# A change to a kernel

A Trainium2 kernel in Tile. Each change is traced through the code before it is run; then its result is given, and at the end why.

## The inputs

The reference program's inputs, by name, type and shape:

~~~text
x: float32 [3125, 256]
src: int32 [53125]
dst: int32 [53125]
edge_type_200: int32 [53125]
edge_weight: float32 [53125]
L0_gnn_Ws: float32 [4, 256, 64]
L0_gnn_bs: float32 [4, 64]
L0_gnn_aw: float32 [4, 129]
L0_gnn_ab: float32 [4]
L0_ffn_gate_w: float32 [256, 16]
L0_ffn_gate_b: float32 [16]
L0_ffn_w1: float32 [16, 256, 512]
L0_ffn_w2: float32 [16, 256, 512]
L0_ffn_w3: float32 [16, 512, 256]
L1_gnn_rel_emb: float32 [200, 256]
L1_gnn_weight_neighbor: float32 [256, 256]
L1_gnn_a: float32 [768, 1]
L1_gnn_W3: float32 [768, 768]
L1_gnn_loop_weight: float32 [256, 256]
L1_gnn_evolve_loop_weight: float32 [256, 256]
L1_ffn_attention_mask: float32 [8, 1, 1, 256]
L1_ffn_wr: float32 [256, 1]
L1_ffn_br: float32 [1]
L1_ffn_w1: float32 [256, 1024]
L1_ffn_b1: float32 [1024]
L1_ffn_w2: float32 [1024, 256]
L1_ffn_b2: float32 [256]
~~~

## The kernel

This version passes the check below. Parts that the changes do not touch are left out, as marked.

~~~python
from collections import deque
from contextlib import ExitStack, contextmanager
import concourse.bass as bass
import concourse.tile as tile
from concourse import mybir
from concourse.bass import ds
from concourse._compat import with_exitstack
from concourse.masks import make_identity
F32 = mybir.dt.float32
BF16 = mybir.dt.bfloat16
F16 = mybir.dt.float16
I32 = mybir.dt.int32
AF = mybir.ActivationFunctionType
OP = mybir.AluOpType
AX = mybir.AxisListType
ENG = mybir.EngineType
P = 128
EPS = 1e-5
class _Kernel:
    def __init__(self, ctx, tc, a, out):
        self.ctx, self.tc, self.nc, self.a, self.out = ctx, tc, tc.nc, a, out
        self.N, self.D = a["x"].shape
# ... lines 23 to 45 left out
        self.main = ctx.enter_context(tc.tile_pool(name="main", bufs=1))
        self.work = ctx.enter_context(tc.tile_pool(name="work", bufs=2))
        self.dram = ctx.enter_context(
            tc.tile_pool(name="dram", bufs=1, space=bass.MemoryType.DRAM)
        )
    @contextmanager
    def banks(self, **tags):
        with self.tc.tile_pool(name="psum", bufs=1, space=bass.MemoryType.PSUM) as pool:
            self.psum, self.tags = pool, tags
            yield
    def ps(self, tag, name, shape=(P, 512), dt=F32):
        return self.psum.tile(list(shape), dt, tag=tag, name=name, bufs=self.tags[tag])
    def ps_a(self, name):
        return self.ps("A", name, (P, 1024))
    def ps_b(self, name):
        return self.ps("B", name)
    def row_bcast(self, dst, src, n, offset=0):
        ap = bass.AP(tensor=src.tensor, offset=src.offset + offset, ap=[[0, P], [1, n]])
        self.nc.sync.dma_start(dst, ap)
    def load_values(self, row, engine, most):
        loads, values = self.nc.values_load_multi_w_load_instructions(
            row, engines=[engine], min_val=0, max_val=most,
            skip_runtime_bounds_check_because="the row is clamped", bass_reorder=False,
        )
        for ins in loads:
            self.tc.keep_in_program_order(ins)
        return values
    def constants(self):
        nc, c = self.nc, self.main
        self.ident = c.tile([P, P], F32, name="ident")
        make_identity(nc, self.ident)
        self.ones = c.tile([P, P], F32, name="ones")
        nc.vector.memset(self.ones, 1.0)
        self.before = c.tile([P, P], F32, name="before")
# ... lines 80 to 83 left out
        self.eps = c.tile([P, 1], F32, name="eps")
        nc.vector.memset(self.eps, EPS)
        assert self.EC <= 512 and self.MT <= 512 and self.half <= 2048
        nums = self.tc.tile_pool(name="nums", bufs=1)
        with nums as pool:
            iota_i = pool.tile([P, 512], I32, name="iota_i")
            nc.gpsimd.iota(iota_i, pattern=[[1, 512]], base=0, channel_multiplier=0)
            self.iota = c.tile([P, 512], F32, name="iota")
            nc.vector.tensor_copy(self.iota, iota_i)
        part_i = self.work.tile([P, 1], I32, name="part_i", bufs=1)
        nc.gpsimd.iota(part_i, pattern=[[1, 1]], base=0, channel_multiplier=1)
        self.pcols = c.tile([P, 3], F32, name="pcols")
# ... lines 96 to 98 left out
        self.norow = c.tile([P, 1], F32, name="norow")
# ... lines 100 to 103 left out
    def load_x(self):
        nc, NT = self.nc, self.NT
        self.x = self.main.tile([P, NT, self.D], F32, name="x")
        full = self.N // P
        nc.gpsimd.memset(self.x[:, NT - 1, :], 0.0)
        xr = self.a["x"][0 : full * P, :].rearrange("(t p) d -> p t d", p=P)
        for t in range(0, full, 6):
            e = min(full, t + 6)
            nc.sync.dma_start(self.x[:, t:e, :], xr[:, t:e, :])
        if full < NT:
            nc.sync.dma_start(self.x[: self.N - full * P, NT - 1, :], self.a["x"][full * P :, :])
    def layer_norm(self, name):
        xn = self.normed(name)
        self.norm_tiles(xn, 0, self.NT)
        return xn
    def normed(self, name):
        return self.main.tile([P, self.NT, self.D], F32, tag="xn", name=name)
    def norm_tiles(self, xn, t0, t1):
        nc = self.nc
        mv = self.work.tile([P, self.NT, 2], F32, name="ln_mv", bufs=2)
        for t in range(t0, t1):
            st = self.work.tile([P, 6], F32, name="ln_st", bufs=4)
            nc.vector.bn_stats(st, self.x[:, t, :])
            nc.vector.bn_aggr(mv[:, t, :], st)
        rs = self.work.tile([P, self.NT], F32, name="ln_rs", bufs=2)
# ... lines 129 to 135 left out
    def norm_pieces(self, xn, t0, t1):
        nc = self.nc
        n = t1 - t0
        mv = self.work.tile([P, self.NT, 2], F32, name="ln_mv", bufs=2)
        for t in range(t0, t1):
            st = self.work.tile([P, 6], F32, name="ln_st", bufs=4)
# ... lines 142 to 145 left out
        rs = self.work.tile([P, self.NT], F32, name="ln_rs", bufs=2)
# ... lines 147 to 155 left out
    def transposed(self, src, n, name, evac=None, pool=None):
        nc, c = self.nc, n // P
        pt = self.ps_b(f"ps_{name}")
        for i in range(c):
            nc.tensor.transpose(pt[:, i * P : (i + 1) * P], src[:, i * P : (i + 1) * P], self.ident)
        dst = (pool or self.work).tile([P, c, P], F32, tag=f"T{c}", name=name, bufs=3)
        (evac or nc.scalar.copy)(dst.rearrange("p c q -> p (c q)"), pt[:, :n])
        return dst
    def ranked(self, pool, key, nb, cols, tiles, name):
        nc = self.nc
        cum = pool.tile([P, nb, cols], F32, name=f"{name}_cum")
        cnt = pool.tile([P, nb], F32, name=f"{name}_cnt")
# ... lines 168 to 176 left out
        n_i = pool.tile([P, nb], I32, name=f"{name}_ni")
        nc.vector.tensor_scalar(n_i, ps2[:, :nb], float(P - 1), None, op0=OP.add)
        nc.vector.tensor_scalar(n_i, n_i, 7, None, op0=OP.logical_shift_right)
        n_f = pool.tile([P, nb], F32, name=f"{name}_nf")
        nc.vector.tensor_copy(n_f, n_i)
        end = pool.tile([P, nb], F32, name=f"{name}_end")
# ... lines 183 to 185 left out
        base = pool.tile([P, nb], F32, name=f"{name}_base")
# ... lines 187 to 193 left out
        bk = pool.tile([1, tiles], F32, name=f"{name}_bk")
# ... lines 195 to 202 left out
        rows, rest = divmod(self.E, EC)
# ... lines 204 to 215 left out
    def sort_constants(self, c):
        nc, EC, NT = self.nc, self.EC, self.NT
        NS, C, NK = self.NS, self.SC, self.NK
        def row(name, pattern, n, dt, base=0, mult=0):
            i = rows.tile([P, n], I32, tag="row_i", name=f"{name}_i", bufs=1)
            nc.gpsimd.iota(i, pattern=pattern, base=base, channel_multiplier=mult)
            t = c.tile([P, n], dt, name=name)
            nc.vector.tensor_copy(t, i)
            return t
        J, KC = self.SJ, NK // self.CH
        with self.tc.tile_pool(name="rows", bufs=1) as rows:
# ... lines 227 to 231 left out
        self.room = c.tile([P, NT], F32, name="room")
# ... lines 233 to 236 left out
        def starts(name, n, step):
            t = c.tile([P, n], F32, name=name)
            nc.gpsimd.memset(t, 1.0)
            nc.gpsimd.memset(t.rearrange("p (a b) -> p a b", b=step)[:, :, 0:1], 0.0)
            return t
# ... lines 242 to 244 left out
        self.before_h = c.tile([P, P], BF16, name="before_h")
        nc.vector.tensor_copy(self.before_h, self.before)
        self.ones_h = c.tile([P, P], BF16, name="ones_h")
        nc.vector.memset(self.ones_h, 1.0)
        self.ident_h = self.main.tile([P, P], F16, name="ident_h")
        nc.vector.tensor_copy(self.ident_h, self.ident)
    def edge_table(self, name, V):
        nc, CH, n = self.nc, self.CH, self.MT + self.OT
        trash = self.NS * P * (self.NK // CH)
        tab = self.dram.tile([n * P // CH + trash, CH * V], F16, name=f"{name}_tab")
        with self.tc.tile_pool(name=f"{name}_init", bufs=1) as pool:
            z = pool.tile([P, P * V], F16, name=f"{name}_z")
            nc.gpsimd.memset(z, 0.0)
            rows = tab[: n * P // CH, :].rearrange("(k a) c -> k (a c)", a=P // CH)
            for k in range(0, n, P):
                m = min(P, n - k)
                nc.sync.dma_start(rows[k : k + m, :], z[:m, :])
        return tab
    def zero_sums(self, name, W):
        nc = self.nc
        sums = self.dram.tile([self.NT, P, W], F32, name=name)
        with self.tc.tile_pool(name=f"{name}_init", bufs=1) as pool:
            z = pool.tile([P, 5, W], F32, name=f"{name}_z")
            nc.gpsimd.memset(z, 0.0)
            for b in range(0, self.NT, 5):
                n = min(5, self.NT - b)
                nc.sync.dma_start(sums[b : b + n].rearrange("b p w -> p b w"), z[:, :n, :])
        return sums
    def sort_edges(self, pool, rp, name, seg, other, value, bits, tab, help, roomy):
        nc, tc, EC, NT, MT, OT = self.nc, self.tc, self.EC, self.NT, self.MT, self.OT
        NS, C, NK, CH, J = self.NS, self.SC, self.NK, self.CH, self.SJ
        KC, PT = NK // CH, P // CH
        assert CH == 8 and PT == 16
        V = tab.shape[1] // CH
        st = {}
        def tl(shape, dt, nm, at=rp, **kw):
            return at.tile(shape, dt, name=f"{name}_{nm}", **kw)
        def tmp(dt, nm="tmp"):
            return rp.tile([P, EC], dt, tag="row", name=f"{name}_{nm}", bufs=16 if roomy else 7)
# ... lines 284 to 334 left out
            def small(nm, k=n, dt=F32):
                return tl([P, k], dt, nm)
            def bs(t):
                return t.rearrange("p (b s) -> p b s", s=NS)
            def sb(t):
                return t.rearrange("p (s b) -> p s b", b=NT)
# ... lines 341 to 471 left out
        def move(s, mp):
            pp, kp, dig, to = st["pp"], st["kp"], st["dig"], st["to"]
            ps = self.ps_b(f"{name}_mv")
            for j0 in range(0, C, J):
# ... lines 476 to 487 left out
                nc.vector.tensor_tensor(
                    rec, hk[:, :, None, :].to_broadcast([P, NK, V, J]),
                    dig[:, None, :, t0 : t0 + J].to_broadcast([P, NK, V, J]), op=OP.mult,
                )
                for j in range(J):
# ... lines 493 to 509 left out
        def load():
            nb, m = self.KB, MT // self.KB
            st["idx"] = self.main.tile([P, MT], I32, tag="idx", name=f"{name}_idx")
            st["row"] = self.main.tile([P, MT], F32, tag="row", name=f"{name}_row")
            st["val"] = self.main.tile([P, MT], F32, tag="val", name=f"{name}_val")
            wide = [
                self.dram.tile([MT // 2, 2 * P + 8], BF16, name=f"{name}_w{i}")
                for i in range(1 + (not bits))
            ]
            with tc.tile_pool(name=f"{name}_back", bufs=1) as bp:
                tk = bp.tile([P, nb, P, V], F16, name=f"{name}_tk")
                rows = tab[: MT * PT, :].rearrange("(k a) (e v) -> k (a e) v", a=PT, v=V)
                for i in range(nb):
                    ld = nc.sync.dma_start(tk[:m, i], rows[i * m : (i + 1) * m])
                    for s in sent:
                        tc.add_manual_dep(
# ... lines 526 to 531 left out
                def turned(v):
                    pt = self.ps("B", f"{name}_pt", (P, 1024), F16)
                    for i in range(nb):
                        nc.tensor.transpose(
                            pt[:, i * P : i * P + m], tk[:m, i, :, v], self.ident_h[:m, :m]
                        )
                    return pt[:, : nb * P].rearrange("p (i k) -> p i k", k=P)[:, :, :m]
                def kept(t):
                    return t.rearrange("p (i k) -> p i k", k=m)
                nc.vector.tensor_scalar(
                    kept(st["idx"]), turned(0), float(self.half), None, op0=OP.add
                )
                nc.vector.tensor_scalar(kept(st["row"]), turned(1), -1.0, None, op0=OP.add)
                for i, w in enumerate(wide):
                    wb = bp.tile([P, nb, P + 8], BF16, name=f"{name}_wb{i}")
# ... lines 547 to 551 left out
                if bits:
                    d = [bp.tile([P, MT], I32, name=f"{name}_d{v}") for v in range(3)]
# ... lines 554 to 560 left out
        st["more"] = self.main.tile([1, 1], I32, tag="more", name=f"{name}_more")
        st["buckets"] = self.dram.tile([4 * P, 1], I32, name=f"{name}_buckets")
        st["tab"], st["V"] = tab, V
        def ranking():
            yield from load_in()
            yield from places()
        return ranking(), [lambda mp, s=s: move(s, mp) for s in range(NS)], load
    def join_bits(self, out, d):
        nc = self.nc
        nc.vector.scalar_tensor_tensor(
            d[0], d[1], 11, d[0], op0=OP.logical_shift_left, op1=OP.bitwise_or
        )
        nc.vector.scalar_tensor_tensor(
            out, d[2], 22, d[0], op0=OP.logical_shift_left, op1=OP.bitwise_or
        )
    def parts(self, dst, src, tmp):
        nc = self.nc
        nc.vector.tensor_copy(dst[0], src)
        nc.vector.tensor_sub(tmp, src, dst[0])
        nc.vector.tensor_copy(dst[1], tmp)
        nc.vector.tensor_sub(tmp, tmp, dst[1])
        nc.vector.tensor_copy(dst[2], tmp)
    def edges_beyond(self, name, st, table, width, near, W, message, sums):
        nc, tc, V, nv = self.nc, self.tc, st["V"], near.shape[2]
        PT = P // self.CH
        more = nc.values_load(
# ... lines 587 to 592 left out
        with tc.If(more > 0):
            with tc.tile_pool(name=f"{name}_far", bufs=1) as pool:
                def tl(nm, shape, dt=F32):
                    return pool.tile([P] + shape, dt, name=f"{name}_{nm}")
                acc = tl("acc", [self.NB, W])
                nc.vector.memset(acc, 0.0)
                with tc.For_i(0, more) as k:
                    rec = tl("rec", [V], F16)
                    nc.sync.dma_start(rec, recs[ds(k, 1)].rearrange("o p v -> p (o v)"))
                    bk = pool.tile([1, 1], I32, name=f"{name}_b")
                    nc.sync.dma_start(bk, st["buckets"][ds(k, 1), :])
                    b = self.load_values(bk[0:1, 0:1], ENG.DVE, self.NB - 1)[0]
                    idx, row, val = tl("i", [1], I32), tl("r", [1]), tl("v", [1])
                    nc.vector.tensor_scalar(idx, rec[:, 0:1], float(self.half), None, op0=OP.add)
                    nc.vector.tensor_scalar(row, rec[:, 1:2], -1.0, None, op0=OP.add)
                    if V == 5:
                        d = tl("d", [3], I32)
# ... lines 610 to 617 left out
                    )
                    oh = tl("oh", [P])
                    nc.vector.tensor_scalar(oh, self.iota[:, :P], row, None, op0=OP.is_equal)
                    pt = self.ps_b("ps_far")
                    nc.tensor.transpose(pt[:, :P], oh, self.ident)
                    oht = tl("oht", [P])
                    nc.vector.tensor_copy(oht, pt[:, :P])
                    mine = tl("mine", [1, nv])
                    nc.vector.tensor_copy(mine, near[:, ds(b, 1), :])
                    pn = self.ps_b("ps_far")
                    nc.tensor.matmul(pn[:, :nv], oht, mine[:, 0, :], start=True, stop=True)
                    msg = message(pool, rows, pn[:, :nv], val, oh)
                    pm = self.ps_b("ps_far")
                    nc.tensor.matmul(pm[:, :W], oh, msg, start=True, stop=True)
                    nc.vector.tensor_tensor(
                        acc[:, ds(b, 1), :], acc[:, ds(b, 1), :], pm[:, None, :W], op=OP.add
                    )
                nc.sync.dma_start(sums.rearrange("b p w -> p b w"), acc[:, : self.NT, :])
    def edge_groups(self):
        out = []
        for b, n in enumerate(self.tiles):
            for j in range(0, n, self.GRP):
                m = min(self.GRP, n - j)
                assert m % 2 == 0
                out.append((b, self.first[b] + j, m, j == 0, j + m == n))
        return out
    def edges(
        self, pool, st, table, width, into, near, others, messages, W, sums, finish,
        fill=(), prepare=None,
    ):
        nc, tc, G = self.nc, self.tc, self.GRP
        nv = near.shape[3]
        hold = self.ps("hold", "ps_hold")
        numbers = hold[:, :256]
        nc.vector.tensor_copy(numbers, self.iota[:, :256])
        self.numbers, self.weights_ps = numbers, hold[:, 256:]
        groups = self.edge_groups()
        wide, live, more, bank, closers = {}, {}, {}, {}, []
        self.queue = deque([fill] if fill else [])
        def piece(most):
            while self.queue and most > 0:
                cost = next(self.queue[0], None)
                if cost is None:
                    self.queue.popleft()
                else:
                    most -= cost
        def spread(g):
            b, k, n, head = groups[g][:4]
            wide[g] = []
            for i, w in enumerate(st["wide"]):
                t = pool.tile([P, G // 2, 2 * P + 8], BF16, name=f"wide{i}", bufs=3)
                src = w[k // 2 : (k + n) // 2, :].rearrange("(o k) r -> o (k r)", o=1)
                nc.sync.dma_start(
                    t[:, : n // 2, :].rearrange("p k r -> p (k r)"),
                    src.to_broadcast([P, n // 2 * (2 * P + 8)]),
                )
                wide[g].append(t[:, : n // 2, : 2 * P])
            if head:
                more[b] = pool.tile([P, W], F32, name="more")
                nc.sync.dma_start(more[b], sums[b])
        def gather(g):
            k, n = groups[g][1:3]
            rows = pool.tile([P, G, into], F32, name="rows", bufs=self.rows_bufs)
            for j in range(n):
                nc.gpsimd.indirect_dma_start(
                    out=rows[:, j, :width], out_offset=None, in_=table,
                    in_offset=bass.IndirectOffsetOnAxis(
                        ap=st["idx"][:, k + j : k + j + 1], axis=0
                    ),
                )
            return rows
        def hots(g):
            b, k, n = groups[g][:3]
            sh = [P, n, P]
            made = []
            for i, (at, _) in enumerate([(self.pcol1, None)] + others):
                t = pool.tile([P, G // 2, 2 * P], BF16, name=f"hot{i}", bufs=2)
                nc.vector.tensor_scalar(
                    t[:, : n // 2, :], wide[g][min(i, 1)], at, None, op0=OP.is_equal
                )
                made.append(t)
            del wide[g]
            oh = pool.tile([P, G, P], F32, name="oh", bufs=self.oh_bufs)
            nc.vector.tensor_tensor(
                oh[:, :n, :], numbers[:, None, :P].to_broadcast(sh),
                st["row"][:, k : k + n, None].to_broadcast(sh), op=OP.is_equal,
            )
            pe = self.ps("near", "ps_near")
            picks = [near[:, b]] + [v for _, v in others]
            for j in range(n):
                for i, (t, v) in enumerate(zip(made, picks)):
                    nc.tensor.matmul(
                        pe[:, j * 3 * nv : (j + 1) * 3 * nv],
                        t[:, j // 2, j % 2 * P : (j % 2 + 1) * P],
                        v.rearrange("p q v -> p (q v)"),
                        start=(i == 0), stop=(i == len(picks) - 1),
                    )
            return oh, pe
        def message(g):
            b, k, n, head, last = groups[g]
            rows, oh, pe = live.pop(g)
            own = pool.tile([P, G, nv], F32, name="near", bufs=3)
            nc.vector.tensor_reduce(
                own[:, :n, :],
                pe[:, : n * 3 * nv].rearrange("p (j q v) -> p j v q", q=3, v=nv), AX.X, OP.add,
            )
            oh, msg = messages(k, n, rows, own, oh)
            if head:
                bank[b] = self.ps("sums", "ps_sums")
            for j in range(n):
                nc.tensor.matmul(
                    bank[b][:, :W], oh[:, j, :], msg[:, j, :],
                    start=(head and j == 0), stop=(last and j == n - 1),
                )
        def close(b):
            acc = pool.tile([P, W], F32, name="acc")
            nc.vector.tensor_add(acc, bank.pop(b)[:, :W], more.pop(b))
            yield from finish(b, acc)
        def go_on():
            for c in list(closers):
                if next(c, self) is self:
                    closers.remove(c)
# ... lines 740 to 761 left out
    def heads_features(self):
        nc, a, NT, D = self.nc, self.a, self.NT, self.D
        H, _, O = a["L0_gnn_Ws"].shape
        self.H, self.O = H, O
        HO, C = H * O, D // P
# ... lines 767 to 769 left out
        aw = small.tile([P, H, awl], F32, name="aw")
        self.row_bcast(aw.rearrange("p h o -> p (h o)"), a["L0_gnn_aw"], H * awl)
        self.aw = aw
        self.ab = small.tile([P, H], F32, name="ab")
        self.row_bcast(self.ab, a["L0_gnn_ab"], H)
        self.table0 = self.dram.tile([self.NP, self.W0], F32, name="table0")
        self.near0 = self.main.tile([P, self.NB, H], F32, name="near0")
        nc.vector.memset(self.near0, 0.0)
        with self.tc.tile_pool(name="feat", bufs=2) as pool:
            w = pool.tile([P, C, HO + 2 * H], F32, name="w_feat", bufs=1)
            bias = pool.tile([P, HO + 2 * H], F32, name="b_feat", bufs=1)
            self.row_bcast(bias[:, :HO], a["L0_gnn_bs"], HO)
            for c in range(C):
                nc.sync.dma_start(
# ... lines 784 to 786 left out
            tmp = pool.tile([P, H, O], F32, name="w_tmp")
            for dst in [w[:, c, :] for c in range(C)] + [bias]:
                for i, lo in enumerate((O, 0)):
                    nc.vector.tensor_mul(
# ... lines 791 to 797 left out
            for t0 in range(0, NT, 5):
                f = pool.tile([P, 5, HO + 2 * H], F32, name="f0")
                n = min(5, NT - t0)
                for t in range(t0, t0 + n):
                    xt = self.transposed(xn[:, t, :], D, "x_t")
                    pf = self.ps_b("ps_f0")
                    for c in range(C):
# ... lines 805 to 807 left out
                        )
                    nc.vector.tensor_add(f[:, t - t0, :], pf[:, : HO + 2 * H], bias)
                nc.vector.tensor_copy(self.near0[:, t0 : t0 + n, :], f[:, :n, HO + H :])
                nc.sync.dma_start(t0v[:, t0 : t0 + n, :], f[:, :n, : self.W0])
    def heads_edges(self, st, fill, done):
        nc, NT, H, O, G, MT = self.nc, self.NT, self.H, self.O, self.GRP, self.MT
        HO, W = H * O, self.W0
        def own_part(own, val, ap):
            for h in range(H):
                nc.vector.tensor_scalar(
                    ap(own, h), val, self.aw[:, h, 2 * O : 2 * O + 1],
                    self.ab[:, h : h + 1], op0=OP.mult, op1=OP.add,
                )
        def far(pool, rows, near, val, oh):
            s = pool.tile([P, H], F32, name="far_s0")
            own_part(s, val, lambda t, h: t[:, h : h + 1])
            nc.vector.tensor_add(s, s, near)
            nc.vector.tensor_add(s, s, rows[:, HO:])
            nc.vector.tensor_scalar(s, s, -1.0 / 20.0, 0.0, op0=OP.mult, op1=OP.min)
            msg = pool.tile([P, W], F32, name="far_m0")
            nc.scalar.activation(msg[:, HO:], s, AF.Exp)
            nc.vector.tensor_tensor(
                msg[:, :HO].rearrange("p (h o) -> p h o", o=O),
                rows[:, :HO].rearrange("p (h o) -> p h o", o=O),
                msg[:, HO:, None].to_broadcast([P, H, O]), op=OP.mult,
            )
            return msg
        self.edges_beyond("s0", st, self.table0, W, self.near0, W, far, self.sums0)
        with self.tc.tile_pool(name="edge0", bufs=2) as pool:
            near = pool.tile([P, NT, 3, H], BF16, name="near0p", bufs=1)
            tmp = pool.tile([P, NT, H], F32, name="near0t", bufs=1)
            self.parts([near[:, :, q, :] for q in range(3)], self.near0[:, :NT, :], tmp)
            own = pool.tile([P, MT, H], F32, name="own", bufs=1)
            own_part(own, st["val"], lambda t, h: t[:, :, h])
            def messages(k, n, rows, near, oh):
                s = pool.tile([P, G, H], F32, name="s0")
                s = s[:, :n, :]
                nc.vector.tensor_add(s, near[:, :n, :], rows[:, :n, HO:])
                nc.vector.tensor_add(s, s, own[:, k : k + n, :])
                nc.vector.tensor_scalar(s, s, -1.0 / 20.0, 0.0, op0=OP.mult, op1=OP.min)
                msg = pool.tile([P, G, W], F32, name="msg0", bufs=3)
                w = self.weights_ps[:, : n * H].rearrange("p (j h) -> p j h", h=H)
                nc.scalar.activation(w, s, AF.Exp)
                nc.scalar.activation(msg[:, :n, HO:], s, AF.Exp)
                nc.vector.tensor_tensor(
                    msg[:, :n, :HO].rearrange("p j (h o) -> p j h o", o=O),
                    rows[:, :n, :HO].rearrange("p j (h o) -> p j h o", o=O),
                    w[:, :, :, None].to_broadcast([P, n, H, O]), op=OP.mult,
                )
                return oh, msg
            def finish(b, acc):
                if b == NT - 1:
                    nc.vector.tensor_scalar(acc[:, HO:], acc[:, HO:], self.norow, None, op0=OP.add)
                r = pool.tile([P, H], F32, name="r0")
                nc.vector.reciprocal(r, acc[:, HO:])
                v = acc[:, :HO].rearrange("p (h o) -> p h o", o=O)
                nc.vector.tensor_tensor(v, v, r[:, :, None].to_broadcast([P, H, O]), op=OP.mult)
                nc.vector.tensor_add(self.x[:, b, :], self.x[:, b, :], acc[:, :HO])
                self.queue.append(done(b))
                yield
            self.edges(
                pool, st, self.table0, W, W, near, [], messages, W, self.sums0, finish, fill
            )
    def gate(self, pool):
        nc, a, NT, D = self.nc, self.a, self.NT, self.D
        NE = a["L0_ffn_w1"].shape[0]
        C = D // P
        assert NT * NE <= 512
        self.xtab = self.dram.tile([self.NP, D], F32, name="xtab")
        xv = self.xtab.rearrange("(t p) d -> p t d", p=P)
        gw = pool.tile([P, C, NE], F32, name="gw")
        nc.sync.dma_start(gw, a["L0_ffn_gate_w"].rearrange("(c p) e -> p c e", p=P))
        self.gate_b = pool.tile([P, NE], F32, name="gb")
        self.row_bcast(self.gate_b, a["L0_ffn_gate_b"], NE)
        self.logits = pool.tile([P, NT, NE], F32, name="logits")
# ... lines 883 to 907 left out
    def experts(self, fill, done):
        nc, tc, a, NT, D = self.nc, self.tc, self.a, self.NT, self.D
        NE, _, HID = a["L0_ffn_w1"].shape
        C, HC = D // P, HID // P
        RT = (2 * self.NP + NE * (P - 1)) // P
        J = self.SJ
        with tc.tile_pool(name="moe", bufs=2) as pool:
            xtab, pr = self.xtab, self.logits
            ytab = self.dram.tile([P * RT, D], F32, name="ytab")
            sh = [P, NT, NE]
            def big(name):
                return pool.tile(sh, F32, name=name, bufs=1)
            def col(name, dt=F32):
                return pool.tile([P, NT], dt, name=name, bufs=1)
            def wide(v):
                return v[:, :, None].to_broadcast(sh)
            m = col("m")
            nc.vector.tensor_reduce(m, pr, AX.X, OP.max)
# ... lines 926 to 929 left out
            nc.vector.tensor_mul(pr, pr, wide(m))
            ie = self.iota[:, None, :NE].to_broadcast(sh)
            hot, top = [], []
            tmp = big("tmp")
            for i in range(2):
                v, ix, oh = col(f"top{i}"), col(f"ix{i}"), big(f"hot{i}")
                nc.vector.tensor_reduce(v, pr, AX.X, OP.max)
                nc.vector.tensor_tensor(tmp, pr, wide(v), op=OP.is_lt)
# ... lines 938 to 941 left out
                nc.vector.tensor_scalar(ix, ix, float(NE - 1), None, op0=OP.min)
                nc.vector.tensor_tensor(oh, ie, wide(ix), op=OP.is_equal)
                if i == 0:
                    nc.vector.scalar_tensor_tensor(
                        pr, oh, -2.0, pr, op0=OP.mult, op1=OP.add
                    )
                hot.append(oh)
                top.append(v)
            gs = col("gs")
# ... lines 951 to 958 left out
            NC = 2 * NT
            ni = pool.tile([P, RT * J], I32, name="num_ri", bufs=1)
            nc.gpsimd.iota(ni, pattern=[[1, RT], [0, J]], base=0, channel_multiplier=0)
            num_r = pool.tile([P, RT, J], F16, name="num_r", bufs=1)
            nc.vector.tensor_copy(num_r.rearrange("p r j -> p (r j)"), ni)
            ti = pool.tile([P, 2, NT], I32, name="tok_i", bufs=1)
            nc.gpsimd.iota(ti, pattern=[[0, 2], [P, NT]], base=0, channel_multiplier=1)
            tok = pool.tile([P, NC], F16, name="tok", bufs=1)
            nc.vector.tensor_scalar(
                tok, ti.rearrange("p i t -> p (i t)"), -float(self.half), None, op0=OP.add
            )
            lo = pool.tile([P, NC], F16, name="lo", bufs=1)
            hi = pool.tile([P, NC], F16, name="hi", bufs=1)
            pi = pool.tile([P, NC], I32, name="place", bufs=1)
# ... lines 973 to 978 left out
            bits = pool.tile([P, NC], I32, name="place_b", bufs=1)
            nc.vector.tensor_scalar(bits, pi, P - 1, None, op0=OP.bitwise_and)
            nc.vector.tensor_copy(lo, bits)
            bits = pool.tile([P, NC], I32, name="place_c", bufs=1)
# ... lines 983 to 985 left out
            for j0 in range(0, NC, J):
                n = min(J, NC - j0)
                hp = pool.tile([P, P, J], F16, name="who_p")
                nc.vector.tensor_tensor(
                    hp[:, :, :n], self.num_p[:, :, :n],
                    lo[:, None, j0 : j0 + n].to_broadcast([P, P, n]), op=OP.is_equal,
                )
                hk = pool.tile([P, RT, J], F16, name="who_k")
                nc.vector.tensor_tensor(
                    hk[:, :, :n], num_r[:, :, :n],
                    hi[:, None, j0 : j0 + n].to_broadcast([P, RT, n]), op=OP.is_equal,
                )
                nc.vector.tensor_tensor(
                    hk[:, :, :n], hk[:, :, :n],
                    tok[:, None, j0 : j0 + n].to_broadcast([P, RT, n]), op=OP.mult,
                )
                for j in range(n):
# ... lines 1003 to 1006 left out
            who = pool.tile([P, RT], I32, name="who", bufs=1)
            nc.vector.tensor_scalar(who, pw[:, :RT], float(self.half), None, op0=OP.add)
            expert = pool.tile([1, RT], I32, name="expert", bufs=1)
            nc.vector.tensor_copy(expert, bk)
            live = {}
            def come(k):
                e = self.load_values(expert[0:1, k : k + 1], ENG.SP, NE - 1)[0]
                w12 = pool.tile([P, 2, C, HID], F32, name="w12", bufs=3)
# ... lines 1015 to 1019 left out
                w3 = pool.tile([P, HC, D], F32, name="w3", bufs=4)
# ... lines 1021 to 1023 left out
                xg = pool.tile([P, D], F32, name="xg", bufs=4)
# ... lines 1025 to 1029 left out
            def hidden(k):
# ... lines 1031 to 1038 left out
                hid = pool.tile([P, HID], F32, name="hid")
# ... lines 1040 to 1042 left out
            def turned(k):
                w3, hid = live.pop(k)
                live[k] = w3, self.transposed(hid, HID, "h_t", pool=pool)
            def result(k):
                w3, ht = live.pop(k)
                py = self.ps_b("ps_y")
                for c in range(HC):
                    nc.tensor.matmul(
                        py[:, :D], ht[:, c, :], w3[:, c, :], start=(c == 0), stop=(c == HC - 1)
                    )
                y = pool.tile([P, D], F32, name="y")
                nc.vector.tensor_copy(y, py[:, :D])
                nc.scalar.dma_start(ytab[k * P : (k + 1) * P, :], y)
# ... lines 1056 to 1068 left out
            for t in range(NT):
                for i in range(2):
                    yg = pool.tile([P, D], F32, name="yg", bufs=6)
# ... lines 1072 to 1080 left out
    def relations_features(self):
        nc, a, NT, D = self.nc, self.a, self.NT, self.D
        C = D // P
        R = a["L1_gnn_rel_emb"].shape[0]
        self.R, self.W1 = R, D + 1
        W3 = a["L1_gnn_W3"].shape[0]
        self.table1 = self.dram.tile([self.NP, D + 1], F32, name="table1")
        self.near1 = self.main.tile([P, self.NB, 1], F32, name="near1")
        nc.vector.memset(self.near1, 0.0)
        RC = -(-R // P)
        self.rel_w = self.main.tile([P, RC, D + 1], F32, name="rel_w")
        nc.vector.memset(self.rel_w[:, :, D:], 1.0)
        self.rel_p = self.main.tile([P, RC, 3, 1], BF16, name="rel_p")
        self.rel_s = self.main.tile([P, R], F32, name="rel_s")
        with self.tc.tile_pool(name="rel", bufs=2) as pool:
            wv = pool.tile([P, W3 // P], F32, name="wv", bufs=1)
            with self.tc.tile_pool(name="rel_a", bufs=1) as ap:
                w3 = ap.tile([P, W3 // P, W3], F32, name="w3a")
                nc.sync.dma_start(w3, a["L1_gnn_W3"].rearrange("(c p) j -> p c j", p=P))
                av = ap.tile([P, W3], F32, name="av")
# ... lines 1101 to 1106 left out
            wx = pool.tile([P, C, D + 2], F32, name="wx", bufs=1)
# ... lines 1108 to 1112 left out
            rt = pool.tile([P, C, R], F32, name="rt", bufs=1)
            for r0 in range(0, R, P):
                n = min(P, R - r0)
                re = pool.tile([P, D], F32, name="re")
# ... lines 1117 to 1123 left out
            for r0 in range(0, R, P):
# ... lines 1125 to 1138 left out
                rs = pool.tile([P, 2], F32, name="rs")
# ... lines 1140 to 1145 left out
            for c in range(C):
                nc.tensor.matmul(
                    ps[:, :R], wv[:, 2 * C + c : 2 * C + c + 1].to_broadcast([P, P]), rt[:, c, :],
                    start=(c == 0), stop=(c == C - 1),
                )
# ... lines 1151 to 1154 left out
            def done(b):
# ... lines 1156 to 1160 left out
                f = pool.tile([P, 5, D + 2], F32, name="f1")
# ... lines 1162 to 1173 left out
    def relations_edges(self, st):
        nc, a, NT, D, R, G, MT = self.nc, self.a, self.NT, self.D, self.R, self.GRP, self.MT
        C = D // P
        W, R0 = D + 1 + R, D + 1
        def weight(al, s, t):
            nc.vector.scalar_tensor_tensor(s, s, 0.01, s, op0=OP.mult, op1=OP.max)
            nc.scalar.activation(al, s, AF.Exp)
            nc.vector.reciprocal(t, al)
            nc.vector.tensor_mul(al, al, t)
        def far(pool, rows, near, val, oh):
            msg = pool.tile([P, W], F32, name="far_m1")
            s = pool.tile([P, 3], F32, name="far_s1")
            nc.vector.scalar_tensor_tensor(
                msg[:, R0:], self.iota[:, :R], val, self.rel_s,
                op0=OP.is_equal, op1=OP.mult, accum_out=s[:, 0:1],
            )
            nc.vector.tensor_add(s[:, 0:1], s[:, 0:1], near)
            nc.vector.tensor_add(s[:, 0:1], s[:, 0:1], rows[:, D:])
            weight(s[:, 1:2], s[:, 0:1], s[:, 2:3])
            nc.vector.tensor_scalar(msg[:, R0:], self.iota[:, :R], val, None, op0=OP.is_equal)
            nc.vector.tensor_copy(msg[:, :R0], rows)
            nc.vector.tensor_scalar(oh, oh, s[:, 1:2], None, op0=OP.mult)
            return msg
        self.edges_beyond("s1", st, self.table1, R0, self.near1, W, far, self.sums1)
        with self.tc.tile_pool(name="edge1", bufs=2) as pool:
            near = pool.tile([P, NT, 3, 1], BF16, name="near1p", bufs=1)
            tmp = pool.tile([P, NT, 1], F32, name="near1t", bufs=1)
            self.parts([near[:, :, q, :] for q in range(3)], self.near1[:, :NT, :], tmp)
            lw = pool.tile([P, C, 2, D], F32, name="lw", bufs=1)
            for i, w in enumerate(("L1_gnn_loop_weight", "L1_gnn_evolve_loop_weight")):
                nc.sync.dma_start(lw[:, :, i, :], a[w].rearrange("(c p) d -> p c d", p=P))
            def prepare(k, n, rows):
                sh = [P, n, R]
                nc.vector.tensor_tensor(
                    rows[:, :n, R0:], self.numbers[:, None, :R].to_broadcast(sh),
                    st["val"][:, k : k + n, None].to_broadcast(sh), op=OP.is_equal,
                )
            def messages(k, n, rows, near, oh):
                s = pool.tile([P, 3, G], F32, name="s1")
                nc.vector.tensor_add(s[:, 0, :n], near[:, :n, 0], rows[:, :n, D])
                weight(s[:, 1, :n], s[:, 0, :n], s[:, 2, :n])
                ow = pool.tile([P, G, P], F32, name="ohw", bufs=3)
                for j in range(n):
                    nc.scalar.activation(
                        ow[:, j, :], oh[:, j, :], AF.Copy, scale=s[:, 1, j : j + 1]
                    )
                return ow, rows
            def finish(t, acc):
                yield
                pt = self.ps_b("ps_cnt")
                rc = [(r0, min(P, R - r0)) for r0 in range(0, R, P)]
                ct = pool.tile([P, len(rc), P], F32, name="ct")
                for i, (r0, n) in enumerate(rc):
                    nc.tensor.transpose(
                        pt[:n, i * P : (i + 1) * P], acc[:, R0 + r0 : R0 + r0 + n], self.ident
                    )
                for i, (r0, n) in enumerate(rc):
                    nc.scalar.copy(ct[:n, i, :], pt[:n, i * P : (i + 1) * P])
                ht = self.transposed(self.h1[:, t, :], D, "x_t")
                yield
                yield
                pr = self.ps_b("ps_rel")
                for i, (r0, n) in enumerate(rc):
                    nc.tensor.matmul(
                        pr[:, : D + 1], ct[:n, i, :], self.rel_w[:n, i, :],
                        start=(i == 0), stop=(i == len(rc) - 1),
                    )
                pw = self.ps_b("ps_loop")
                for c in range(C):
                    nc.tensor.matmul(
                        pw[:, : 2 * D], ht[:, c, :], lw[:, c].rearrange("p i d -> p (i d)"),
                        start=(c == 0), stop=(c == C - 1),
                    )
                yield
                xt = self.x[:, t, :]
                v = pool.tile([P, D], F32, name="agg")
                nc.vector.tensor_add(v, acc[:, :D], pr[:, :D])
                nc.vector.scalar_tensor_tensor(xt, v, 0.0, xt, op0=OP.max, op1=OP.add)
                has = pool.tile([P, 2], F32, name="has")
                nc.vector.tensor_scalar(has[:, 0:1], pr[:, D : D + 1], 0.0, None, op0=OP.is_gt)
                nc.vector.tensor_scalar(has[:, 1:2], pr[:, D : D + 1], 0.0, None, op0=OP.is_le)
                for i in range(2):
                    nc.vector.scalar_tensor_tensor(
                        xt, pw[:, i * D : (i + 1) * D], has[:, i : i + 1], xt,
                        op0=OP.mult, op1=OP.add,
                    )
                self.queue.append(self.route(t))
            others = [(self.pcols[:, 1 + i : 2 + i], self.rel_p[:, i]) for i in range(-(-R // P))]
            self.edges(
                pool, st, self.table1, R0, W, near, others, messages, W, self.sums1, finish,
                prepare=prepare,
            )
    def router(self, pool):
        nc, a, N, NT, D = self.nc, self.a, self.N, self.NT, self.D
        HID = a["L1_ffn_w1"].shape[1]
        C, HC = D // P, HID // P
        w1 = pool.tile([P, C, HID], F32, name="w1", bufs=1)
        nc.sync.dma_start(w1, a["L1_ffn_w1"].rearrange("(c p) h -> p c h", p=P))
        w2 = pool.tile([P, HC, D], F32, name="w2", bufs=1)
        nc.sync.dma_start(w2, a["L1_ffn_w2"].rearrange("(c p) d -> p c d", p=P))
        b2 = pool.tile([P, D], F32, name="b2", bufs=1)
        self.row_bcast(b2, a["L1_ffn_b2"], D)
        b1r = pool.tile([HC, P], F32, name="b1r", bufs=1)
# ... lines 1277 to 1279 left out
        b1 = pool.tile([P, HC], F32, name="b1", bufs=1)
        nc.vector.tensor_copy(b1, pb[:, :HC])
        self.ffn_w = w1, w2, b1, b2
        wr = pool.tile([P, D], F32, name="wr")
        self.row_bcast(wr, a["L1_ffn_wr"], D)
        br = pool.tile([P, 1], F32, name="br")
        self.row_bcast(br, a["L1_ffn_br"], 1)
        wc = pool.tile([P, NT], F32, name="wc")
        wrow = pool.tile([P, NT * P], F32, name="wrow")
        after = pool.tile([P, P], F32, name="after")
# ... lines 1290 to 1294 left out
        rank = pool.tile([P, NT, 3 + len(ends)], F32, name="rank")
        nc.vector.memset(rank, 0.0)
        z = self.h1
        def count(t, s, e, op, i):
            if e > s:
                cmp = pool.tile([P, NT * P], BF16, name="cmp")
                nc.vector.tensor_scalar(
                    cmp[:, s:e], wrow[:, s:e], wc[:, t : t + 1], None, op0=op, op1=OP.add,
                    accum_out=rank[:, t, i : i + 1],
                )
        def route(b):
# ... lines 1306 to 1311 left out
            for t in range(t0, t1):
                junk = pool.tile([P, D], F32, name="junk")
# ... lines 1314 to 1319 left out
            for t in range(t0, t1, 4):
                n = min(4, t1 - t)
                pw = self.ps_b("ps_row")
                for j in range(n):
                    nc.tensor.transpose(
                        pw[:, j * P : (j + 1) * P],
                        wc[:, t + j : t + j + 1].to_broadcast([P, P]), self.ident,
                    )
                nc.scalar.copy(wrow[:, t * P : (t + n) * P], pw[:, : n * P])
# ... lines 1329 to 1334 left out
            for t in range(t0, t1):
# ... lines 1336 to 1338 left out
                eq = pool.tile([P, P], F32, name="eq")
                nc.vector.scalar_tensor_tensor(
                    eq[:, : hi - lo], wrow[:, lo:hi], wc[:, t : t + 1], after[:, : hi - lo],
                    op0=OP.is_equal, op1=OP.mult, accum_out=rank[:, t, 2:3],
                )
                yield 2.2
        self.route, self.rank, self.wc = route, rank, wc
    def depths(self):
        nc, a, N, NT, D = self.nc, self.a, self.N, self.NT, self.D
        HID = a["L1_ffn_w1"].shape[1]
        C, HC = D // P, HID // P
        kk = max(1, int(0.5 * N))
        kk = kk - 1 if kk > 1 else 1
        with self.tc.tile_pool(name="ffn", bufs=2) as pool:
            w1, w2, b1, b2 = self.ffn_w
            z, wc = self.h1, self.wc
            cf = pool.tile([P, NT], F32, name="cf", bufs=1)
            nc.vector.tensor_reduce(cf, self.rank, AX.X, OP.add)
            nc.vector.scalar_tensor_tensor(cf, cf, float(kk), wc, op0=OP.is_lt, op1=OP.mult)
            for t0 in range(0, NT, 4):
                nt = min(4, NT - t0)
                zt = pool.tile([P, C, 512], F32, name="zt4")
# ... lines 1361 to 1367 left out
                h = pool.tile([P, HC, 512], F32, name="h4")
                for f in range(HC):
# ... lines 1370 to 1375 left out
                    nc.scalar.activation(
                        h[:, f, : nt * P], ph[:, : nt * P], AF.Gelu_apprx_tanh, bias=b1[:, f : f + 1]
                    )
                for i in range(nt):
# ... lines 1380 to 1386 left out
                    o = pool.tile([P, D], F32, name="o", bufs=3)
# ... lines 1388 to 1394 left out
    def run(self):
# ... lines 1396 to 1398 left out
        self.ones_row = self.main.tile([P, self.EC], F32, name="ones_row")
# ... lines 1400 to 1402 left out
        general = dict(A=2, B=4)
        at_edges = dict(near=2, sums=2, hold=1, B=3)
        with tc.tile_pool(name="sort_c", bufs=1) as consts:
            with self.banks(**general):
                self.sort_constants(consts)
                with tc.tile_pool(name="sort0", bufs=1) as pool:
                    with tc.tile_pool(name="rank0", bufs=1) as rank:
# ... lines 1410 to 1416 left out
                    with tc.tile_pool(name="move0", bufs=1) as moves:
# ... lines 1418 to 1423 left out
            with tc.tile_pool(name="sort1", bufs=1) as pool:
                with self.banks(**at_edges), tc.tile_pool(name="rank1", bufs=1) as rank:
# ... lines 1426 to 1428 left out
                    )
                    self.rows_bufs, self.oh_bufs = 3, 3
                    self.heads_edges(st, ranking, self.gate(pool))
                with self.banks(**general):
                    features = self.relations_features()
                    with tc.tile_pool(name="move1", bufs=1) as moves:
# ... lines 1435 to 1437 left out
        with tc.tile_pool(name="route", bufs=1) as pool:
# ... lines 1439 to 1445 left out
def kernel_body(ctx: ExitStack, tc: tile.TileContext, a: dict, out: bass.AP):
    _Kernel(ctx, tc, a, out).run()
_INS = [
# ... lines 1449 to 1455 left out
_OUTS = [((3125, 256), "float32")]
def kernel(**inputs):
# ... lines 1458 to 1464 left out
    for name in _INS:
        v = _np.ascontiguousarray(inputs[name])
        arrays[f"in_{name}_dram"] = v
        args[name] = nc.dram_tensor(
# ... lines 1469 to 1471 left out
    for i, (shape, dtype) in enumerate(_OUTS):
        dt = _mybir.dt.from_np(_np.dtype(dtype))
        outs.append(nc.dram_tensor(f"out_{i}_dram", shape, dt, kind="ExternalOutput").ap())
# ... lines 1475 to 1480 left out
~~~

## The check

Each version is built for the chip and then run in the instruction-level simulator with its race detector on. The run must end, and the outputs must be finite and agree with the reference within bounds. A version can fail by a data race, a semaphore race, a deadlock, NaN or inf, wrong values, a read of memory that it has not written, or a refusal by the build. The simulator fills memory that was never written with NaN and refuses most reads of bytes that still belong to an earlier tile. Tile gives a tile its slot at its first write; tiles of one tag take their slots in the order in which the code first writes them, while other ready work may be reordered; a deadlock over slots is found when the kernel is built.

## Change 1, to the kernel above

~~~diff
--- before.py
+++ after.py
@@ -697,11 +697,11 @@
                 )
                 made.append(t)
             del wide[g]
-            oh = pool.tile([P, G, P], F32, name="oh", bufs=self.oh_bufs)
-            nc.vector.tensor_tensor(
-                oh[:, :n, :], numbers[:, None, :P].to_broadcast(sh),
-                st["row"][:, k : k + n, None].to_broadcast(sh), op=OP.is_equal,
-            )
+            far = pool.tile([P, G, P], F32, name="off", bufs=2)
+            for j in range(n):
+                nc.scalar.activation(
+                    far[:, j, :], self.iota[:, :P], AF.Abs, bias=st["row"][:, k + j : k + j + 1]
+                )
             pe = self.ps("near", "ps_near")
             picks = [near[:, b]] + [v for _, v in others]
             for j in range(n):
@@ -712,7 +712,7 @@
                         v.rearrange("p q v -> p (q v)"),
                         start=(i == 0), stop=(i == len(picks) - 1),
                     )
-            return oh, pe
+            return far, pe
         def message(g):
             b, k, n, head, last = groups[g]
             rows, oh, pe = live.pop(g)
@@ -839,7 +839,9 @@
             self.parts([near[:, :, q, :] for q in range(3)], self.near0[:, :NT, :], tmp)
             own = pool.tile([P, MT, H], F32, name="own", bufs=1)
             own_part(own, st["val"], lambda t, h: t[:, :, h])
-            def messages(k, n, rows, near, oh):
+            def messages(k, n, rows, near, off):
+                oh = pool.tile([P, G, P], F32, name="oh", bufs=self.oh_bufs)
+                nc.scalar.activation(oh[:, :n, :], off[:, :n, :], AF.Relu, bias=1.0, scale=-1.0)
                 s = pool.tile([P, G, H], F32, name="s0")
                 s = s[:, :n, :]
                 nc.vector.tensor_add(s, near[:, :n, :], rows[:, :n, HO:])
@@ -1212,10 +1214,12 @@
                 s = pool.tile([P, 3, G], F32, name="s1")
                 nc.vector.tensor_add(s[:, 0, :n], near[:, :n, 0], rows[:, :n, D])
                 weight(s[:, 1, :n], s[:, 0, :n], s[:, 2, :n])
+                nc.vector.tensor_scalar(s[:, 2, :n], s[:, 1, :n], -1.0, None, op0=OP.mult)
                 ow = pool.tile([P, G, P], F32, name="ohw", bufs=3)
                 for j in range(n):
                     nc.scalar.activation(
-                        ow[:, j, :], oh[:, j, :], AF.Copy, scale=s[:, 1, j : j + 1]
+                        ow[:, j, :], oh[:, j, :], AF.Relu,
+                        bias=s[:, 1, j : j + 1], scale=s[:, 2, j : j + 1],
                     )
                 return ow, rows
             def finish(t, acc):
~~~

### Trace

1. The diff, hunk by hunk.
 - `hots`: removes tile `oh` (`[P, G, P]` F32, tag `oh`, `self.oh_bufs`) and its single vector `is_equal`. Adds tile `far`, tag `off`, same shape, `bufs=2`, filled by n scalar-engine `AF.Abs` activations of `self.iota[:, :P]`, with `bias=st["row"][:, k + j : k + j + 1]`.
 - `hots` return: `far, pe` in place of `oh, pe`.
 - `heads_edges.messages`: allocates `oh` there and fills it with `AF.Relu`, `bias=1.0, scale=-1.0`, from `off`.
 - `relations_edges.messages`: one vector multiply by -1.0 into `s[:, 2, :n]`; the n activations that fill `ow` become `AF.Relu` with `bias=s[:, 1, j]` and `scale=s[:, 2, j]`.
 - No PSUM tag, DMA or semaphore is written by hand.

2. New operands in `hots`. `self.iota` is the `[P, 512]` F32 tile written in `constants` by `nc.vector.tensor_copy(self.iota, iota_i)`. `st["row"]` is `[P, MT]` F32, written in `load`. Both are SBUF; the output row is 128 F32 elements in SBUF. The bias is a `[P, 1]` column, which the Trainium skill (ScalarE: Activation LUTs) allows as a per-partition pointer operand. The write covers `far[:, j, :]` for j in 0..n-1, exactly the part read later through `off[:, :n, :]` or `oh[:, j, :]`. No unwritten bytes are read.

3. Does `off` with two buffers hang? `hots(g)` writes `off` and then `pe`, tag `near`; `at_edges` gives `near=2`. Both are held until `message(g)`, which reads `pe` in the `tensor_reduce` and then `off` inside `messages(k, n, rows, own, oh)`. The third `pe` needs the first one's read in `message(g-2)`, and the read of `off` for g-2 is in that same call. The loop that drives these (left out) therefore already cannot run more than two groups ahead, since `pe` has two banks. The scalar reads of `off` for g-2 depend on `rows`, `own` and earlier work only, not on group g. No cycle follows from the printed lines.

4. Tag `oh` in the heads phase: it is now first written in `message` and read by the matmuls `oh[:, j, :], msg[:, j, :]` of that same call, so its life is shorter than before. Its first write is the `Relu`, covering `:n`, and the matmuls read j below n. Nothing closes wrongly here.

5. Now the values. What does an Abs activation with this bias produce? The Trainium skill (ScalarE: Activation LUTs) gives `out = func(scale * in + bias)`. No `scale` is passed, and the plain reading of the call is a scale of one. So `far[p, j, q] = |q + row[p, k + j]|`. For the following `Relu(1 - off)` to be a one-hot at `q == row`, `off` has to be `|q - row|`.

6. Could `st["row"]` hold negated rows? `load` writes `nc.vector.tensor_scalar(kept(st["row"]), turned(1), -1.0, None, op0=OP.add)`, which is the stored number minus one. The removed lines compared the same tile with `numbers` by `OP.is_equal`, and `numbers` is a copy of `self.iota[:, :256]`, non-negative. The far path does the same: `row` is `rec[:, 1:2] - 1` and is compared with `self.iota[:, :P]`. So real edges have rows 0..127 in positive sign. Records still zero from `edge_table` give row -1, which matched no column before. The diff has no hunk that negates the tile. The suspicion stays open and is run by hand next.

7. Numbers for one column.
 - Row 0: off = 0, 1, 2, ..., so `Relu(1 - off)` is 1 at q = 0. Correct.
 - Row 5: off = 5, 6, ..., 132; 1 - off is at most -4; every element is 0. The edge is lost.
 - Row 127: off = 127..254; all zero.
 - Row -1 (an empty slot): off = 1, 0, 1, 2, ...; the result is 1 at q = 1. Empty slots are now counted into row 1.
 - The first, a middle and the last group behave alike, as the formula depends only on `row`.

8. What follows in `heads_edges`. The matmuls put `oh^T @ msg` into `bank[b][:, :W]`, with `start` at the head's first j, so the bank is overwritten by finite sums. Partitions 2..127 receive zeros in all W columns, the H weight columns `HO:` among them. `close(b)` forms `acc = bank + more`. `more[b]` comes from `sums[b]`, which `zero_sums` filled with 0.0; only edges that did not fit their bucket, handled in `edges_beyond` under `tc.If(more > 0)`, can add to it. The near edges, the main body, add nothing to rows 2..127.

9. Does any line guard a zero denominator? `finish` has `if b == NT - 1:` with `self.norow` added to `acc[:, HO:]`; that touches only the last tile, so tiles 0..NT-2 have no such term. Next comes `nc.vector.reciprocal(r, acc[:, HO:])`: for partition 2 of tile 0 this is 1/0, inf. Then `v * r` is 0 * inf, NaN, and `nc.vector.tensor_add(self.x[:, b, :], self.x[:, b, :], acc[:, :HO])` carries the NaN into `self.x`, the residual stream from which later layers and the output come. So the fault is not merely wrong finite numbers.

10. Remaining: the relations arithmetic. `weight` leaves its reciprocal in `s[:, 2, :n]`, its last use being the `tensor_mul`; the new multiply then overwrites it with the negated weight. Tile orders the vector write, the earlier vector read and the scalar reads of `s`. `Relu(w - w*off)` is `w * Relu(1 - off)` for positive w, so the form is sound, but the same sign fault makes the aggregates wrong there as well.

11. Remaining: function sets and build. The Trainium skill (ScalarE: Activation LUTs) names relu and abs as filler functions in every table set, so `Exp` next to them is served. The float `bias=1.0` is an immediate to that engine. Space: the heads phase gains two `[P, G, P]` F32 slots, 2 * G * 512 bytes a partition; `GRP` is set in unprinted lines, so the total cannot be formed. In the relations phase `off` takes the place of the old `oh`.

12. Weighing. Slots, ordering and operands show no fault in the printed lines. The missing negation of `row` is certain on every schedule and empties nearly every row's denominator in the first edge phase, where `reciprocal` meets zero without a guard. The forecast is that the run will meet inf at `r0` and NaN in `self.x`, ahead of any comparison of values. A space refusal remains a small possibility.

Verdict before the run: it produces NaN or inf (chance of passing: 3 in 100).

### Result

The version produced NaN or inf.

~~~text
NonfiniteError: r0_2534 has 32256 nonfinite elements, 98.4375%
~~~

## Trying a fix

Steps 5 to 9 found it: 98.4375% of `r0_2534` is 126 of 128 partitions, hence 32256 elements, matching rows 2..127 with zero denominators. The repair must supply `|row - q|`; `scale=-1.0` on the shared `AF.Abs` call does so for both phases without negating `st["row"]`.

~~~diff
--- before.py
+++ after.py
@@ -701,5 +701,6 @@
             for j in range(n):
                 nc.scalar.activation(
-                    far[:, j, :], self.iota[:, :P], AF.Abs, bias=st["row"][:, k + j : k + j + 1]
+                    far[:, j, :], self.iota[:, :P], AF.Abs,
+                    bias=st["row"][:, k + j : k + j + 1], scale=-1.0,
                 )
             pe = self.ps("near", "ps_near")
~~~

With the scale, the distance is 0 only at `q == row` and at least 1 elsewhere, so `Relu` gives an exact one-hot; row -1 gives `q + 1` and selects nothing. In the relations phase `w - w` is exactly zero at distance 1. No tile, byte or instruction is added, and the failing version already reached the simulator. The remaining risk is a fault in the relations phase that the early stop hid, which looks small. Chance of passing: 93 in 100.

The patched version passed the check.

Of the message, the share bears out rows 2..127. The count of 32256 is 256 elements in each of 126 partitions: `finish` reads the `[P, H]` tile through `r[:, :, None].to_broadcast([P, H, O])`, and H * O is 256.

The pass confirms that the negated input yields the one-hot in both edge phases of the simulated run; the patched version was not run on a chip. The patch cures the fault and gives up nothing: `off`, both `Relu` forms and `bufs=2` stay. No other printed place needs mending. No hunk was run alone, so the relations rewrite is borne out only together with the rest.

## Why change 1 failed

The deciding rule is the one on the Trainium skill's page ScalarE: Activation LUTs, `out = func(scale * in + bias)`: a bias is only ever added, so a difference needs a minus sign on one of its terms, by a negative `scale` or by a negated operand. Before the change, `OP.is_equal` compared the column number with `row` directly. It needed no sign, matched nothing for an empty slot, and filled the sums that the unguarded reciprocal divides by. By that formula a chip would lose the same edges (not run).

The trace in hindsight. Steps 5 to 9 decided it: the missing sign, the rows run by hand, and the unguarded reciprocal.

Step 5 took the unprinted default scale as one; the share of nonfinite elements supports that. Step 8's account of which edges reach `edges_beyond`, and step 3's of the driving loop, rested on left-out lines. The patched version passes with `off` still at `bufs=2`, which settles step 3's slot question and step 11's space question for the build and the simulator. The relations fault of step 10 has the same origin, so the patch removes it; its own effect was never seen in a run.

To carry over. When an equality compare is replaced by an activation of a distance, write out func(scale * in + bias) with the actual signs for a row of 0, a middle row and the empty-slot value, then follow any emptied sums to their divisor.
